# A change to a kernel

A Trainium2 kernel in raw Bass for eight cores. Each change is traced through the code before it is run; then its result is given, and at the end why.

## The inputs

From the reference program:

~~~python
kernel_name = 'mk_seq_preln_d1_jaxref_2048_846929'
def setup_inputs(seed: int = 0):
    np.random.seed(seed)
    _w = jnp.asarray
    def _L0_attn_setup():
        import jax, jax.numpy as jnp
        import numpy as np
        B, T, D, S = (4, 4096, 2048, 2048)
        EPS = 1e-05
        def _rmsnorm(x, w, eps):
            var = jnp.mean(jnp.square(x), axis=-1, keepdims=True)
            return x * jax.lax.rsqrt(var + eps) * w
        def _linear_scan(f, z):
            def step(h, fz):
                f_t, z_t = fz
                h = f_t * h + z_t
                return (h, h)
            h0 = jnp.zeros((f.shape[0], f.shape[2]), dtype=f.dtype)
            fT = jnp.swapaxes(f, 0, 1)
            zT = jnp.swapaxes(z, 0, 1)
            _, hs = jax.lax.scan(step, h0, (fT, zT))
            return jnp.swapaxes(hs, 0, 1)
        key = jax.random.key(seed)
        ks = jax.random.split(key, 10)
        sd = 1.0 / np.sqrt(D)
        ss = 1.0 / np.sqrt(S)
        return {'x': jax.random.normal(ks[0], (B, T, D), dtype=jnp.float32), 'rms_w': jnp.ones((D,), dtype=jnp.float32), 'Wf_w': jax.random.uniform(ks[1], (S, D), minval=-sd, maxval=sd, dtype=jnp.float32), 'Wf_b': jax.random.uniform(ks[2], (S,), minval=-sd, maxval=sd, dtype=jnp.float32), 'Wzg_w': jax.random.uniform(ks[3], (S, D), minval=-sd, maxval=sd, dtype=jnp.float32), 'Wz_w': jax.random.uniform(ks[4], (S, D), minval=-sd, maxval=sd, dtype=jnp.float32), 'Wga_w': jax.random.uniform(ks[5], (S, D), minval=-sd, maxval=sd, dtype=jnp.float32), 'Wgb_w': jax.random.uniform(ks[6], (S, D), minval=-sd, maxval=sd, dtype=jnp.float32), 'Wout_w': jax.random.uniform(ks[7], (D, S), minval=-ss, maxval=ss, dtype=jnp.float32), 'Wout_b': jax.random.uniform(ks[8], (D,), minval=-ss, maxval=ss, dtype=jnp.float32)}
    _L0_attn_in = _L0_attn_setup()
    def _L0_ffn_setup():
        import jax, jax.numpy as jnp
        import numpy as np
        TOPK = 2
        key = jax.random.key(seed)
        ks = jax.random.split(key, 6)
        B, T, H, S, r, ad = (2, 4096, 2048, 32, 16, 32)
        h = jax.random.normal(ks[0], (B, T, H), dtype=jnp.float32)
        Wr = jax.random.normal(ks[1], (S, H), dtype=jnp.float32) * 0.02
        U = jax.random.normal(ks[2], (S, H, r), dtype=jnp.float32) * 0.02
        V = jax.random.normal(ks[3], (S, r, H), dtype=jnp.float32) * 0.02
        attr = jax.random.normal(ks[4], (S, ad), dtype=jnp.float32) * 0.02
        Wa = jax.random.normal(ks[5], (1, ad), dtype=jnp.float32) * 0.02
        return {'h': h, 'Wr': Wr, 'U': U, 'V': V, 'attr': attr, 'Wa': Wa}
    _L0_ffn_in = _L0_ffn_setup()
    _d = {
        "L0_attn_x": _L0_attn_in["x"],
        "L0_attn_rms_w": _L0_attn_in["rms_w"],
        "L0_attn_Wf_w": _L0_attn_in["Wf_w"],
        "L0_attn_Wf_b": _L0_attn_in["Wf_b"],
        "L0_attn_Wzg_w": _L0_attn_in["Wzg_w"],
        "L0_attn_Wz_w": _L0_attn_in["Wz_w"],
        "L0_attn_Wga_w": _L0_attn_in["Wga_w"],
        "L0_attn_Wgb_w": _L0_attn_in["Wgb_w"],
        "L0_attn_Wout_w": _L0_attn_in["Wout_w"],
        "L0_attn_Wout_b": _L0_attn_in["Wout_b"],
        "L0_ffn_Wr": _L0_ffn_in["Wr"],
        "L0_ffn_U": _L0_ffn_in["U"],
        "L0_ffn_V": _L0_ffn_in["V"],
        "L0_ffn_attr": _L0_ffn_in["attr"],
        "L0_ffn_Wa": _L0_ffn_in["Wa"],
    }
    _x0 = _d["L0_attn_x"]
    _d["L0_attn_x"] = jax.random.normal(jax.random.fold_in(jax.random.key(seed), 1), (8, 2048, 2048), dtype=_x0.dtype)
    del _x0
    return _d
~~~

## The kernel

This version passes the check below. Parts that the changes do not touch are left out, as marked.

~~~python
import numpy as np
from contextlib import ExitStack
import concourse.bass as bass
import concourse.mybir as mybir
from concourse.bass_utils import run_bass_kernel_spmd
F32 = mybir.dt.float32
BF16 = mybir.dt.bfloat16
AF = mybir.ActivationFunctionType
ALU = mybir.AluOpType
AX = mybir.AxisListType
EPS = 1e-5
D = T = S = 2048
NE, R, AD = 32, 16, 32
KD = 16
NC = 16
NJ = 8
H = 512
GA, GB, ZG, Z, F = range(5)
A11, S3, A12, A22, S1, S2, S4 = range(7)
B11, T4, B21, B22, T1, T2, T3 = range(7)
BANK_A, BANK_D, BANK_B, BANK_C = range(4)
PRODUCTS = (("P1", A11, B11, BANK_A), ("P6", S2, T2, BANK_D), ("P7", S3, T3, BANK_B),
            ("P5", S1, T1, BANK_C), ("P2", A12, B21, BANK_A), ("P4", A22, T4, BANK_B),
            ("P3", S4, B22, BANK_C))
BANK_OF = {"11": BANK_A, "22": BANK_D, "21": BANK_B, "12": BANK_C}
STEPS = [(p, b, sc) for p, b in ((GA, 0), (GB, 0), (ZG, 0), (GA, 1), (GB, 1), (ZG, 1), (Z, 0), (Z, 1), (F, 0), (F, 1))
# ... lines 27 to 41 stand in the diff
    return 4 * ((g + 1) % 2)
def quarter(step):
    return str(step[1] + 1) + str(step[2] + 1)
def tr_bank(c):
    return 4 + 2 * (c % 2)
def dve_blocks(c):
    return 8 * (c % 2)
class Signal:
    def __init__(self, sem, known, step=1):
        self.sem, self.known, self.step = sem, known, step
        self.n = 0
        self.table = {}
    def mark(self, *key):
        self.n += self.step
        self.table[key] = self.n
        return self.step
    def at(self, *key):
        return self.known[key] if self.known else self.step
def build_program():
    return emit_program(emit_program({})[1])[0]
def emit_program(tables):
    nc = bass.Bass("TRN2", target_bir_lowering=False)
    x_h = nc.dram_tensor("x", [T, D], F32, kind="ExternalInput")
    wp_h = nc.dram_tensor("wp", [5 * NJ * 128, 4096], F32, kind="ExternalInput")
    wo_h = nc.dram_tensor("wo", [4 * 128, KD * 512], F32, kind="ExternalInput")
    u_h = nc.dram_tensor("u", [128, KD * 512], F32, kind="ExternalInput")
# ... lines 68 to 75 left out
    out_h = nc.dram_tensor("out", [T, D], F32, kind="ExternalOutput")
# ... lines 77 to 81 left out
    E = es.enter_context
    aop = E(nc.sbuf_tensor("aop", [128, 2 * 7 * 8 * H], BF16))
    wset = E(nc.sbuf_tensor("wset", [128, 3 * 7 * 1024], BF16))
    cu = E(nc.sbuf_tensor("cu", [128, 6 * H], F32))
# ... lines 86 to 88 left out
    fh = E(nc.sbuf_tensor("fh", [128, 4 * 1024], BF16))
    idbf = E(nc.sbuf_tensor("idbf", [128, 128], BF16))
    rmsw = E(nc.sbuf_tensor("rmsw_s", [128, KD], F32))
    wfb = E(nc.sbuf_tensor("wfb_s", [128, KD], F32))
    wr_sb = E(nc.sbuf_tensor("wr_sb", [128, KD * NE], BF16))
# ... lines 94 to 97 left out
    stats = E(nc.sbuf_tensor("stats", [128, 2 * 24], F32))
    lnp = E(nc.sbuf_tensor("lnp", [128, NC * 12], F32))
    l2 = E(nc.sbuf_tensor("l2", [128, 2 * 8], F32))
    rt = E(nc.sbuf_tensor("rt", [128, 2 * 16], F32))
    top8 = E(nc.sbuf_tensor("top8", [128, 2 * 8], F32))
    zap = E(nc.sbuf_tensor("zap", [128, 2 * NE], F32))
    msk = E(nc.sbuf_tensor("msk", [128, 2 * NE], F32))
    pexp = E(nc.sbuf_tensor("pexp", [128, 2 * NE], F32))
    g0 = E(nc.sbuf_tensor("g0", [128, 2 * NE], F32))
    junk = E(nc.sbuf_tensor("junk", [128, 2 * NE], F32))
    ps = [E(nc.psum_tensor(f"ps{i}", [128, 512], F32)) for i in range(8)]
# ... lines 109 to 127 left out
    u_sb = aop1[:, 8192:16384]
    v_sb = aop1[:, 16384:24576]
    h2t = [aop0[:, 24576:26624], aop0[:, 26624:28672]]
    x1 = [aop1[:, 24576:28672].bitcast(F32), cu[:, 0:2048], wset[:, 17408:21504].bitcast(F32),
# ... lines 132 to 134 left out
    h2 = [wset[:, 4096:6144], wset[:, 11264:13312]]
    gu = [wset[:, 6144:6656], wset[:, 6656:7168]]
    xin2 = [wset[:, 7168:11264].bitcast(F32), fh[:].bitcast(F32)]
    gut = [cu[:, 2048:2304].bitcast(BF16), cu[:, 2304:2560].bitcast(BF16)]
    psb = [p[:].bitcast(BF16) for p in ps]
    sc_ps = ps[7][:, 0:NE]
    gut_ps = psb[7][:, 512:1024]
# ... lines 142 to 153 left out
    uv_ld = [signal(f"uv_ld{n}", 16) for n in range(2)]
    b_ld = signal("b_ld", 16)
    g_ld = [signal(f"g_ld{b}", 16) for b in range(2)]
    x2_ld = [signal(f"x2_ld{b}", 16) for b in range(2)]
    out_st = [signal(f"out_st{b}", 16) for b in range(4)]
    pe_aw = signal("pe_aw")
    pe_tr = signal("pe_tr")
    pe_prod = signal("pe_prod")
    pe_wout = signal("pe_wout")
    pe_h2t = signal("pe_h2t")
    pe_route = signal("pe_route")
    pe_v = signal("pe_v")
# ... lines 166 to 172 left out
    act_ln2 = signal("act_ln2")
    act_route = signal("act_route")
# ... lines 175 to 179 left out
    dve_gate = signal("dve_gate")
    dve_x1 = signal("dve_x1")
    dve_ln2 = signal("dve_ln2")
    dve_route = signal("dve_route")
    dve_out = signal("dve_out")
# ... lines 185 to 189 left out
                e.wait_ge(pe_prod.sem, pe_prod.at(LAST[m - 3], "P3"))
# ... lines 191 to 196 left out
            e.wait_ge(act_ln.sem, act_ln.at("shift", c))
# ... lines 198 to 201 left out
        e.dma_start(out=idbf[:], in_=id_h[:, :]).then_inc(idbf_ld.sem, idbf_ld.mark("all"))
# ... lines 203 to 210 left out
                e.dma_start(out=wr_sb[:], in_=wr_h[:, :]).then_inc(wr_ld.sem, wr_ld.mark("all"))
# ... lines 212 to 218 left out
                e.dma_start(out=vb_h[:, :], in_=v_h[:, :]).then_inc(cast_st.sem, cast_st.mark("all"))
    def sync_program(e):
# ... lines 221 to 228 left out
        for j in range(NJ - 1):
            for i in range(2):
                for b in range(2):
                    e.wait_ge(dve_gate.sem, dve_gate.at(j, i, "gated", b))
# ... lines 233 to 235 left out
        for b in range(2):
            e.wait_ge(g_st[b].sem, g_st[b].at(NJ - 2))
        e.wait_ge(pe_prod.sem, pe_prod.at(LAST[NSET - 3], "P3"))
        load_g(e, 0)
        e.wait_ge(dve_gate.sem, dve_gate.at(NJ - 1, Z, 1, "12"))
        e.dma_start(out=bout, in_=woutb_h[:, :].to_broadcast([128, D])).then_inc(b_ld.sem, b_ld.mark("all"))
        e.wait_ge(pe_prod.sem, pe_prod.at(LAST[NSET - 2], "P3"))
        load_x2(e, 0)
        e.wait_ge(pe_prod.sem, pe_prod.at(NG - 1, "P3"))
        e.dma_start(out=wo_sb[3], in_=wob_h[384:512, :]).then_inc(wo_ld[3].sem, wo_ld[3].mark("all"))
        e.dma_start(out=u_sb, in_=ub_h[:, :]).then_inc(uv_ld[0].sem, uv_ld[0].mark("all"))
        e.wait_ge(dve_gate.sem, dve_gate.at(NJ - 1, 1, "gated", 1))
        load_x2(e, 1)
        load_g(e, 1)
        e.dma_start(out=v_sb, in_=vb_h[:, :]).then_inc(uv_ld[1].sem, uv_ld[1].mark("all"))
        for c in range(NC):
            if c + 2 < NC:
                e.wait_ge(dve_x1.sem, dve_x1.at(c, 3))
                load_x2(e, c + 2)
            if c % 2 == 1 and c // 2 + 2 < 8:
                e.wait_ge(pe_wout.sem, pe_wout.at(c, 3))
                if c == 3:
                    for b in range(2, 4):
                        e.wait_ge(g_st[b].sem, g_st[b].at(NJ - 2))
                load_g(e, c // 2 + 2)
# ... lines 261 to 267 stand in the diff
        e.dma_start(out=xin2[c % 2], in_=x_h[c * 128:(c + 1) * 128, :]
                    ).then_inc(x2_ld[c % 2].sem, x2_ld[c % 2].mark(c))
    def load_g(e, q):
        e.dma_start(out=gin[q % 2], in_=gs_h[q * 128:(q + 1) * 128, :]
                    ).then_inc(g_ld[q % 2].sem, g_ld[q % 2].mark(q))
    def store_out(e, c):
        e.wait_ge(dve_out.sem, dve_out.at(c, 3))
        e.dma_start(out=out_h[c * 128:(c + 1) * 128, :], in_=x1[c % 4]
                    ).then_inc(out_st[c % 4].sem, out_st[c % 4].mark(c))
    def wait_evac(e, c):
        if dve_blocks(c):
            e.wait_ge(dve_ev.sem, dve_ev.at(c))
        e.wait_ge(act_ev.sem, act_ev.at(c, KD - 1))
    def tensor_program(e):
        def transpose_x(c):
# ... lines 283 to 285 left out
            for k in range(KD):
                ins = e.transpose(psb[tr_bank(c) + k // 8][:, (k % 8) * 128:(k % 8 + 1) * 128],
                                  xn0[c % 3][:, k * 128:(k + 1) * 128], idbf[:])
            ins.then_inc(pe_tr.sem, pe_tr.mark(c))
        def step(h):
            p, b, sc = STEPS[h]
            if b == 0 and sc == 0:
# ... lines 293 to 295 left out
            elif h == 0:
                e.wait_ge(act_aw.sem, act_aw.at("all"))
            out = ps[step_bank(h)][:]
            for k in range(KD):
                ins = e.matmul(out, w_op(p, ((B11, T4), (B21, B22))[k // 8][sc])[:, (k % 8) * 128:(k % 8 + 1) * 128],
                               a_op(0, ((A11, A12), (S3, A22))[b][k // 8])[:, (k % 8) * H:(k % 8 + 1) * H],
                               start=(k == 0), stop=(k == KD - 1))
            ins.then_inc(pe_prod.sem, pe_prod.mark("step", p, b, sc))
        def product(g, name, op, wop, bank):
# ... lines 305 to 307 left out
            for kk in range(8):
                ins = e.matmul(out, w_op(m, wop)[:, kk * 128:(kk + 1) * 128],
# ... lines 310 to 324 left out
        e.wait_ge(const_ld.sem, const_ld.at("all"))
        e.matmul(ps[0][:, 0:NE], wat[:, :], attrt[:, :], start=True, stop=True
                 ).then_inc(pe_aw.sem, pe_aw.mark("all"))
        e.wait_ge(idbf_ld.sem, idbf_ld.at("all"))
# ... lines 329 to 337 left out
        for g in range(NG):
            j, p, i = GROUPS[g]
            m = SET_OF[g]
            for name, op, wop, bank in PRODUCTS:
                if name == "P1":
                    e.wait_ge(w_ld[m % 3].sem, w_ld[m % 3].at(m))
                    if g == 0:
                        wait_evac(e, NC - 2)
                        wait_evac(e, NC - 1)
                    bank_free(g, "11")
                elif name == "P6":
# ... lines 349 to 352 left out
                elif name == "P7":
# ... lines 354 to 357 left out
                elif name == "P5":
                    bank_free(g, "12")
                elif name == "P2":
                    e.wait_ge(act_c1.sem, act_c1.at(g))
                elif name == "P4":
                    e.wait_ge(dve_tsum.sem, dve_tsum.at(m, "T4"))
                    e.wait_ge(dve_u.sem, dve_u.at(g, "u3"))
                elif name == "P3":
                    if g in (0, 5):
                        e.wait_ge(dve_ssum.sem, dve_ssum.at(i, "S4"))
# ... lines 368 to 426 stand in the diff
            e.wait_ge(g_ld[(c // 2) % 2].sem, g_ld[(c // 2) % 2].at(c // 2))
        e.wait_ge(act_bias.sem, act_bias.at(c, n))
        gt = gin[(c // 2) % 2]
        for k in range(KD):
            if k == KD - 2 and n == 0 and c in (0, 8):
                e.wait_ge(dve_gate.sem, dve_gate.at(NJ - 1, c // 8, "gated", 1))
            if k < KD - 2:
                tokens = gt[:, k * 256 + (c % 2) * 128:k * 256 + (c % 2 + 1) * 128]
            else:
                tokens = state_of(og, c // 8, k - KD + 2)[:, (c % 8) * 128:(c % 8 + 1) * 128]
            ins = e.matmul(ps[n][:], tokens,
                           wo_sb[n][:, k * 512:(k + 1) * 512], start=False, stop=(k == KD - 1),
                           skip_group_check=True)
        ins.then_inc(pe_wout.sem, pe_wout.mark(c, n))
    def scalar_program(e):
        def scale_of(c):
            w = lnp[:, c * 12:(c + 1) * 12]
            e.wait_ge(dve_ln.sem, dve_ln.at("stat", c))
            e.activation(w[:, 4:6], w[:, 2:4], AF.Ln).then_inc(act_ln.sem, act_ln.mark("ln", c))
            e.wait_ge(act_ln.sem, act_ln.at("ln", c))
            e.activation(w[:, 6:8], w[:, 4:6], AF.Exp, scale=-0.5).then_inc(act_ln.sem, act_ln.mark("rs", c))
            e.wait_ge(act_ln.sem, act_ln.at("rs", c))
            e.activation(w[:, 9:11], w[:, 6:8], AF.Identity, scale=w[:, 11:12]
                         ).then_inc(act_ln.sem, act_ln.mark("shift", c))
        def evac_of(c):
            i, half, t0 = c // 8, (c // 4) % 2, (c % 4) * 128
            e.wait_ge(pe_tr.sem, pe_tr.at(c))
            for k in range(dve_blocks(c), KD):
                dst = a_op(i, (A11, A12, S3, A22)[2 * half + k // 8])
                e.activation(dst[:, (k % 8) * H + t0:(k % 8) * H + t0 + 128],
                             psb[tr_bank(c) + k // 8][:, (k % 8) * 128:(k % 8 + 1) * 128], AF.Identity,
                             scale=rmsw[:, k:k + 1]).then_inc(act_ev.sem, act_ev.mark(c, k))
        def bias_of(c, n):
            if c > 0:
                e.wait_ge(dve_x1.sem, dve_x1.at(c - 1, n))
            e.activation(ps[n][:], bout[:, n * 512:(n + 1) * 512], AF.Identity,
                         bias=lnp[:, c * 12 + 9:c * 12 + 10]).then_inc(act_bias.sem, act_bias.mark(c, n))
        def gate_of(j, p, i, q, bank):
            if p == F:
                blk = 2 * j + int(q[1]) - 1
                if (j, i) != (0, 0):
                    jp, ip = (j, 0) if i else (j - 1, 1)
                    e.wait_ge(dve_gate.sem, dve_gate.at(jp, ip, "scan", int(q[1]) - 1))
# ... lines 470 to 472 left out
            if p == ZG:
                e.wait_ge(dve_gate.sem, dve_gate.at(j, GB, i, q))
            elif j > 0:
                e.wait_ge(dve_gate.sem, dve_gate.at(j - 1, Z, i, q))
            elif i == 1:
                e.wait_ge(pe_tr.sem, pe_tr.at(NC - 1))
            e.activation(block_of(sg, i, q), bank[:], AF.Silu if p == GA else AF.Sigmoid
                         ).then_inc(act_gate.sem, act_gate.mark(j, p, i, q))
        def group_gate(g, q):
            if q == "11":
                e.wait_ge(pe_prod.sem, pe_prod.at(g, "P2"))
            else:
                e.wait_ge(dve_u.sem, dve_u.at(g, q))
            gate_of(*GROUPS[g], q, ps[base_of(g) + BANK_OF[q]])
        for dst, src in ((rmsw[:], rmsw_h), (wfb[:], wfb_h), (attrt[:], attrt_h), (wat[:], wat_h)):
            e.dma_start(out=dst, in_=src[:, :]).then_inc(const_ld.sem, const_ld.mark("all"))
        e.wait_ge(pe_aw.sem, pe_aw.at("all"))
        e.activation(awb[:], ps[0][:, 0:NE], AF.Sigmoid).then_inc(act_aw.sem, act_aw.mark("all"))
        e.wait_ge(const_ld.sem, const_ld.at("all"))
        e.activation(junk[:, 0:1], rmsw[:, 0:1], AF.Exp)
# ... lines 493 to 496 left out
        for h in range(NS):
            if 5 + h < NC:
                scale_of(5 + h)
            p, b, sc = STEPS[h]
            if p in (GA, ZG, F):
                e.wait_ge(pe_prod.sem, pe_prod.at("step", p, b, sc))
                gate_of(0, p, 0, quarter(STEPS[h]), ps[step_bank(h)])
            if 4 + h < NC:
                evac_of(4 + h)
        for g in range(NG):
            gates = GROUPS[g][1] in (GA, ZG, F)
            e.wait_ge(pe_prod.sem, pe_prod.at(g, "P1"))
# ... lines 509 to 567 stand in the diff
            st = stats[:, (c % 2) * 24:(c % 2 + 1) * 24]
            x = xin0[c % 6]
            e.wait_ge(x_ld[c % 6].sem, x_ld[c % 6].at(c))
            for q in range(4):
                e.bn_stats(st[:, 6 * q:6 * q + 6], x[:, q * 512:(q + 1) * 512]
                           ).then_inc(dve_ln.sem, dve_ln.mark("bns", c, q))
            e.wait_ge(dve_ln.sem, dve_ln.n)
            e.bn_aggr(w[:, 0:2], st).then_inc(dve_ln.sem, dve_ln.mark("aggr", c))
            e.wait_ge(dve_ln.sem, dve_ln.n)
            e.tensor_scalar(w[:, 3:4], w[:, 1:2], 1.0 + EPS, EPS * EPS, ALU.mult, ALU.add
                            ).then_inc(dve_ln.sem, dve_ln.mark("var", c))
            e.tensor_scalar_add(w[:, 2:3], w[:, 1:2], EPS).then_inc(dve_ln.sem, dve_ln.mark("var1", c))
            e.tensor_scalar_mul(w[:, 11:12], w[:, 0:1], -1.0).then_inc(dve_ln.sem, dve_ln.mark("stat", c))
        def evac_of(c):
# ... lines 582 to 586 left out
            e.tensor_tensor(dst, psb[tr_bank(c)].rearrange("p (k t) -> p k t", k=8),
                            rmsw[:, 0:8].rearrange("p (k o) -> p k o", o=1).to_broadcast([128, 8, 128]),
                            ALU.mult).then_inc(dve_ev.sem, dve_ev.mark(c))
        def s_sums_12(i):
            wait_evac(e, 8 * i + 6)
            wait_evac(e, 8 * i + 7)
            e.wait_ge(pool_xn.sem, pool_xn.at(NC - 1))
# ... lines 594 to 599 left out
        def s_sums_34(i):
            if i == 0:
                e.wait_ge(pe_prod.sem, pe_prod.at("step", F, 1, 1))
# ... lines 603 to 627 left out
        def group_gate(g, q):
            if q == "11":
                e.wait_ge(pe_prod.sem, pe_prod.at(g, "P2"))
            else:
                e.wait_ge(dve_u.sem, dve_u.at(g, q))
            gate_of(*GROUPS[g], q, ps[base_of(g) + BANK_OF[q]])
# ... lines 634 to 650 left out
                e.wait_ge(const_ld.sem, const_ld.at("all"))
            if c >= 2:
                evac_of(c - 1)
        for h in range(NS):
            if 5 + h < NC:
                stats_of(5 + h)
            p, b, sc = STEPS[h]
# ... lines 658 to 669 left out
        for g in range(NG):
# ... lines 671 to 676 left out
            e.wait_ge(pe_prod.sem, pe_prod.at(g, "P6"))
            e.wait_ge(act_c1.sem, act_c1.at(g))
            e.tensor_tensor(u2, bank_d[:], c1, ALU.add).then_inc(dve_u.sem, dve_u.mark(g, "u2"))
            e.wait_ge(pe_prod.sem, pe_prod.at(g, "P7"))
            e.wait_ge(dve_u.sem, dve_u.at(g, "u2"))
            e.tensor_tensor(u3, bank_b[:], u2, ALU.add).then_inc(dve_u.sem, dve_u.mark(g, "u3"))
            e.wait_ge(pe_prod.sem, pe_prod.at(g, "P5"))
            e.wait_ge(dve_u.sem, dve_u.at(g, "u3"))
            e.tensor_tensor(bank_d[:], bank_c[:], u3, ALU.add).then_inc(dve_u.sem, dve_u.mark(g, "22"))
            if after:
                scan(jp, ip, 1)
            if p in (GB, Z):
                group_gate(g, "22")
                group_gate(g, "11")
            if g in SUMS_IN:
                t_sums(SUMS_IN[g])
            e.wait_ge(pe_prod.sem, pe_prod.at(g, "P4"))
            e.tensor_tensor(bank_b[:], bank_b[:], u2, ALU.add).then_inc(dve_u.sem, dve_u.mark(g, "21"))
            if p in (GB, Z):
                group_gate(g, "21")
            if after:
                gated(jp, ip, 0)
            e.wait_ge(pe_prod.sem, pe_prod.at(g, "P3"))
            e.tensor_tensor(bank_c[:], bank_c[:], u2, ALU.add).then_inc(dve_u.sem, dve_u.mark(g, "12"))
            if p in (GB, Z):
                group_gate(g, "12")
            if after:
                gated(jp, ip, 1)
            if g == 2:
                s_sums_34(0)
            if p == F:
                scan(j, i, 0)
        lnp3 = lnp[:].rearrange("p (c w) -> p c w", w=12)
        e.tensor_scalar_add(lnp3[:, :, 8:9], lnp3[:, :, 6:7], 1.0).then_inc(dve_ln.sem, dve_ln.mark("one"))
        scan(NJ - 1, 1, 1)
# ... lines 712 to 742 stand in the diff
        e.wait_ge(dve_ln2.sem, dve_ln2.n)
        if c >= 2:
            e.wait_ge(act_ln2.sem, act_ln2.at("h2", c - 2))
        e.bn_aggr(w[:, 0:2], st).then_inc(dve_ln2.sem, dve_ln2.mark("aggr", c))
        e.wait_ge(dve_ln2.sem, dve_ln2.n)
        e.tensor_scalar_add(w[:, 2:3], w[:, 1:2], EPS).then_inc(dve_ln2.sem, dve_ln2.mark("var", c))
        e.tensor_scalar_mul(w[:, 6:7], w[:, 0:1], -1.0).then_inc(dve_ln2.sem, dve_ln2.mark("stat", c))
        e.wait_ge(act_ln2.sem, act_ln2.at("shift", c))
        if c >= 2:
            e.wait_ge(pe_h2t.sem, pe_h2t.at(c - 2))
        e.tensor_scalar(h2[c % 2][:, 1024:2048], x1[c % 4][:, 1024:2048], w[:, 4:5], w[:, 5:6],
                        ALU.mult, ALU.add).then_inc(dve_ln2.sem, dve_ln2.mark("h2", c))
    def h2t_half(e, c):
        e.wait_ge(pe_h2t.sem, pe_h2t.at(c))
        if c >= 2:
            e.wait_ge(pe_route.sem, pe_route.at(c - 2, "hu"))
        e.tensor_copy(h2t[c % 2][:, 0:1024], psb[4]).then_inc(dve_ln2.sem, dve_ln2.mark("h2t", c))
    def route_head(e, c):
        b = c % 2
        r = rt[:, b * 16:(b + 1) * 16]
        t8, zp, mk = top8[:, b * 8:(b + 1) * 8], zap[:, b * NE:(b + 1) * NE], msk[:, b * NE:(b + 1) * NE]
        e.wait_ge(pe_route.sem, pe_route.at(c, "sc"))
        e.max(out=t8, in_=sc_ps).then_inc(dve_route.sem, dve_route.mark(c, "max"))
        e.wait_ge(dve_route.sem, dve_route.n)
        e.tensor_scalar_mul(r[:, 0:1], t8[:, 0:1], -1.0).then_inc(dve_route.sem, dve_route.mark(c, "negm"))
        e.memset(t8[:, 2:8], -1e30).then_inc(dve_route.sem, dve_route.mark(c, "two"))
        e.wait_ge(dve_route.sem, dve_route.n)
        e.match_replace(out=zp, in_to_replace=t8, in_values=sc_ps, imm_value=-1e30
                        ).then_inc(dve_route.sem, dve_route.mark(c, "zap"))
        e.wait_ge(dve_route.sem, dve_route.n)
        e.tensor_tensor(mk, zp, sc_ps, ALU.not_equal).then_inc(dve_route.sem, dve_route.mark(c, "msk"))
    def route_tail(e, c):
        b = c % 2
        r = rt[:, b * 16:(b + 1) * 16]
        mk, px, gg, jk = (t[:, b * NE:(b + 1) * NE] for t in (msk, pexp, g0, junk))
        e.wait_ge(dve_route.sem, dve_route.n)
        e.wait_ge(act_route.sem, act_route.at(c, "exp"))
        e.scalar_tensor_tensor(gg, px, 1.0, mk, ALU.mult, ALU.mult, accum_out=r[:, 2:3]
                               ).then_inc(dve_route.sem, dve_route.mark(c, "g0"))
        e.wait_ge(dve_route.sem, dve_route.n)
        e.scalar_tensor_tensor(jk, gg, 1.0, awb[:], ALU.mult, ALU.mult, accum_out=r[:, 3:4]
                               ).then_inc(dve_route.sem, dve_route.mark(c, "gaw"))
        e.scalar_tensor_tensor(r[:, 4:5], r[:, 1:2], 1e-8, r[:, 2:3], ALU.mult, ALU.add
                               ).then_inc(dve_route.sem, dve_route.mark(c, "den"))
        e.wait_ge(dve_route.sem, dve_route.n)
        e.reciprocal(r[:, 5:6], r[:, 4:5]).then_inc(dve_route.sem, dve_route.mark(c, "rec"))
        e.wait_ge(dve_route.sem, dve_route.n)
        e.tensor_scalar(r[:, 6:7], r[:, 3:4], r[:, 5:6], 0.2, ALU.mult, ALU.mult
                        ).then_inc(dve_route.sem, dve_route.mark(c, "gate"))
        e.wait_ge(dve_route.sem, dve_route.n)
        e.tensor_scalar(r[:, 7:8], r[:, 6:7], 0.9, r[:, 5:6], ALU.add, ALU.mult
                        ).then_inc(dve_route.sem, dve_route.mark(c, "rf"))
        e.wait_ge(dve_route.sem, dve_route.n)
        e.wait_ge(pe_route.sem, pe_route.at(c, "hu"))
        if c >= 2:
            e.wait_ge(pe_route.sem, pe_route.at(c - 2, "gut"))
        e.scalar_tensor_tensor(gu[b].rearrange("p (e r) -> p e r", r=R),
                               ps[6][:].rearrange("p (e r) -> p e r", r=R), r[:, 7:8],
                               gg.rearrange("p (e o) -> p e o", o=1).to_broadcast([128, NE, R]),
                               ALU.mult, ALU.mult).then_inc(dve_route.sem, dve_route.mark(c, "gu"))
    def add_v(e, c):
# ... lines 804 to 810 stand in the diff
        block.scalar(scalar_program)
        block.sync(sync_program)
        block.tensor(tensor_program)
        block.vector(vector_program)
    return nc, {name: s.table for name, s in signals.items()}
def host_layouts(ins):
    order = ("Wga_w", "Wgb_w", "Wzg_w", "Wz_w", "Wf_w")
    f32 = lambda name: np.asarray(ins[name], dtype=np.float32)
    wp = np.empty((NJ, 5, 128, 2, 2, 8, 128), dtype=np.float32)
    for pr, name in enumerate(order):
        W = f32(f"L0_attn_{name}").reshape(NJ, 2, 128, 2, 8, 128)
        wp[:, pr] = W.transpose(0, 5, 3, 1, 4, 2)
    wp = wp.reshape(5 * NJ * 128, 4096)
    wo = np.ascontiguousarray(f32("L0_attn_Wout_w").reshape(4, 512, KD, 128).transpose(0, 3, 2, 1)
                              ).reshape(4 * 128, KD * 512)
    u = np.ascontiguousarray(f32("L0_ffn_U").transpose(1, 0, 2).reshape(KD, 128, NE * R).transpose(1, 0, 2)
                             ).reshape(128, KD * NE * R)
    v = np.ascontiguousarray(f32("L0_ffn_V").reshape(4, 128, D).transpose(1, 0, 2)).reshape(128, 4 * D)
    wr = np.ascontiguousarray(f32("L0_ffn_Wr").T.reshape(KD, 128, NE).transpose(1, 0, 2)).reshape(128, KD * NE)
    rmsw = np.ascontiguousarray(f32("L0_attn_rms_w").reshape(KD, 128).T)
    wfb = np.ascontiguousarray(f32("L0_attn_Wf_b").reshape(KD, 128).T)
    woutb = np.ascontiguousarray(f32("L0_attn_Wout_b").reshape(1, D))
# ... lines 833 to 850 left out
~~~

## The check

Each version is built for the chip and then run in the instruction-level simulator with its race detector on. The run must end, and the outputs must be finite and agree with the reference within bounds. A version can fail by a data race, a semaphore race, a deadlock, NaN or inf, wrong values, a read of memory that it has not written, or a refusal by the build. The simulator fills memory that was never written with NaN and refuses most reads of bytes that still belong to an earlier tile.

## Change 1, to the kernel above

~~~diff
--- before.py
+++ after.py
@@ -27,15 +27,17 @@
          for sc in range(2)]
 NS = len(STEPS)
 GROUPS = [(0, p, 1) for p in range(5)]
-GROUPS += [(j, p, i) for j in range(1, NJ) for p in range(5) for i in range(2)]
+GROUPS += [(j, p, i) for j in range(1, NJ)
+           for p, i in ((GA, 0), (GA, 1), (GB, 0), (GB, 1), (ZG, 0), (ZG, 1), (Z, 0), (F, 0), (Z, 1), (F, 1))]
 NG = len(GROUPS)
 WHEN = {key: g for g, key in enumerate(GROUPS)}
 SET_OF = [5 + g if j == 0 else 5 * j + 5 + p for g, (j, p, i) in enumerate(GROUPS)]
 NSET = SET_OF[-1] + 1
 FIRST = {m: SET_OF.index(m) for m in range(5, NSET)}
 LAST = {m: NG - 1 - SET_OF[::-1].index(m) for m in range(5, NSET)}
-SUMS_IN = {FIRST[m] - (1 if m <= 10 else 2): m for m in range(6, NSET)}
-V_BANK = (6, 4, 5, 6)
+SUMS_IN = {FIRST[m] - (1 if m <= 10 or m % 5 == F else 2): m for m in range(6, NSET)}
+def v_bank(c, n):
+    return n if c >= NC - 3 else (6, 4, 5, 6)[n]
 def step_bank(h):
     return 2 * ((h // 2) % 2) + h % 2
 def base_of(g):
@@ -261,7 +263,11 @@
             if c >= 2:
                 store_out(e, c - 2)
         store_out(e, NC - 2)
-        store_out(e, NC - 1)
+        for n in range(4):
+            e.wait_ge(dve_out.sem, dve_out.at(NC - 1, n))
+            e.dma_start(out=out_h[(NC - 1) * 128:NC * 128, n * 512:(n + 1) * 512],
+                        in_=x1[(NC - 1) % 4][:, n * 512:(n + 1) * 512]
+                        ).then_inc(out_st[(NC - 1) % 4].sem, out_st[(NC - 1) % 4].mark(NC - 1))
         for c in range(NC - 4, NC):
             e.wait_ge(out_st[c % 4].sem, out_st[c % 4].at(c))
     def load_x2(e, c):
@@ -368,59 +374,84 @@
                     e.wait_ge(dve_u.sem, dve_u.at(g, "22"))
                 product(g, name, op, wop, bank)
         e.wait_ge(wr_ld.sem, wr_ld.at("all"))
-        for c in range(NC + 2):
+        def transpose_gu(c):
+            e.wait_ge(dve_route.sem, dve_route.at(c, "gu"))
+            for k in range(4):
+                ins = e.transpose(gut_ps[:, k * 128:(k + 1) * 128], gu[c % 2][:, k * 128:(k + 1) * 128], idbf[:])
+            ins.then_inc(pe_route.sem, pe_route.mark(c, "gut"))
+        def v_of(c, ns):
+            e.wait_ge(act_route.sem, act_route.at(c, "gut"))
+            for n in ns:
+                if c == NC - 3:
+                    e.wait_ge(dve_x1.sem, dve_x1.at(NC - 1, n))
+                elif c > NC - 3:
+                    e.wait_ge(dve_out.sem, dve_out.at(c - 1, n))
+                elif n == 3:
+                    e.wait_ge(dve_out.sem, dve_out.at(c, 0))
+                for k in range(4):
+                    ins = e.matmul(ps[v_bank(c, n)][:], gut[c % 2][:, k * 128:(k + 1) * 128],
+                                   v_sb[:, k * D + n * 512:k * D + (n + 1) * 512],
+                                   start=(k == 0), stop=(k == 3))
+                ins.then_inc(pe_v.sem, pe_v.mark(c, n))
+        def transpose_h2(c, v):
+            e.wait_ge(act_ln2.sem, act_ln2.at("h2", c))
+            e.wait_ge(dve_ln2.sem, dve_ln2.at("h2", c))
+            if v >= 0:
+                e.wait_ge(dve_out.sem, dve_out.at(v, 1))
+            for k in range(KD):
+                if k == 8 and v >= 0:
+                    e.wait_ge(dve_out.sem, dve_out.at(v, 2))
+                ins = e.transpose(psb[4 + k // 8][:, (k % 8) * 128:(k % 8 + 1) * 128],
+                                  h2[c % 2][:, k * 128:(k + 1) * 128], idbf[:])
+            ins.then_inc(pe_h2t.sem, pe_h2t.mark(c))
+        def scores_and_u(c, v):
+            e.wait_ge(dve_ln2.sem, dve_ln2.at("h2t", c))
+            e.wait_ge(act_ln2.sem, act_ln2.at("h2t", c))
+            if v >= 0:
+                e.wait_ge(dve_out.sem, dve_out.at(v, 3))
+            ht = h2t[c % 2]
+            for k in range(KD):
+                ins = e.matmul(sc_ps, ht[:, k * 128:(k + 1) * 128], wr_sb[:, k * NE:(k + 1) * NE],
+                               start=(k == 0), stop=(k == KD - 1))
+            ins.then_inc(pe_route.sem, pe_route.mark(c, "sc"))
+            for k in range(KD):
+                ins = e.matmul(ps[6][:], ht[:, k * 128:(k + 1) * 128], u_sb[:, k * 512:(k + 1) * 512],
+                               start=(k == 0), stop=(k == KD - 1))
+            ins.then_inc(pe_route.sem, pe_route.mark(c, "hu"))
+        for c in range(NC - 1):
             wout(e, c, 0)
-            if 2 <= c:
-                e.wait_ge(dve_route.sem, dve_route.at(c - 2, "gu"))
-                for k in range(4):
-                    ins = e.transpose(gut_ps[:, k * 128:(k + 1) * 128],
-                                      gu[c % 2][:, k * 128:(k + 1) * 128], idbf[:])
-                ins.then_inc(pe_route.sem, pe_route.mark(c - 2, "gut"))
+            if c >= 2:
+                transpose_gu(c - 2)
             wout(e, c, 1)
-            if 2 <= c:
-                if c == 2:
-                    e.wait_ge(uv_ld[1].sem, uv_ld[1].at("all"))
-                e.wait_ge(act_route.sem, act_route.at(c - 2, "gut"))
-                for n in range(4):
-                    if n == 3:
-                        e.wait_ge(dve_out.sem, dve_out.at(c - 2, 0))
-                    for k in range(4):
-                        ins = e.matmul(ps[V_BANK[n]][:], gut[c % 2][:, k * 128:(k + 1) * 128],
-                                       v_sb[:, k * D + n * 512:k * D + (n + 1) * 512],
-                                       start=(k == 0), stop=(k == 3))
-                    ins.then_inc(pe_v.sem, pe_v.mark(c - 2, n))
-            if 1 <= c <= NC:
-                e.wait_ge(act_ln2.sem, act_ln2.at("h2", c - 1))
-                e.wait_ge(dve_ln2.sem, dve_ln2.at("h2", c - 1))
-                if c >= 2:
-                    e.wait_ge(dve_out.sem, dve_out.at(c - 2, 1))
-                for k in range(KD):
-                    if k == 8 and c >= 2:
-                        e.wait_ge(dve_out.sem, dve_out.at(c - 2, 2))
-                    ins = e.transpose(psb[4 + k // 8][:, (k % 8) * 128:(k % 8 + 1) * 128],
-                                      h2[(c - 1) % 2][:, k * 128:(k + 1) * 128], idbf[:])
-                ins.then_inc(pe_h2t.sem, pe_h2t.mark(c - 1))
+            if c == 2:
+                e.wait_ge(uv_ld[1].sem, uv_ld[1].at("all"))
+            if c >= 2:
+                v_of(c - 2, range(4))
+            if c >= 1:
+                transpose_h2(c - 1, c - 2)
             wout(e, c, 2)
-            if 1 <= c <= NC:
-                if c == 1:
-                    e.wait_ge(uv_ld[0].sem, uv_ld[0].at("all"))
-                e.wait_ge(dve_ln2.sem, dve_ln2.at("h2t", c - 1))
-                e.wait_ge(act_ln2.sem, act_ln2.at("h2t", c - 1))
-                if c >= 2:
-                    e.wait_ge(dve_out.sem, dve_out.at(c - 2, 3))
-                ht = h2t[(c - 1) % 2]
-                for k in range(KD):
-                    ins = e.matmul(sc_ps, ht[:, k * 128:(k + 1) * 128], wr_sb[:, k * NE:(k + 1) * NE],
-                                   start=(k == 0), stop=(k == KD - 1))
-                ins.then_inc(pe_route.sem, pe_route.mark(c - 1, "sc"))
-                for k in range(KD):
-                    ins = e.matmul(ps[6][:], ht[:, k * 128:(k + 1) * 128], u_sb[:, k * 512:(k + 1) * 512],
-                                   start=(k == 0), stop=(k == KD - 1))
-                ins.then_inc(pe_route.sem, pe_route.mark(c - 1, "hu"))
+            if c == 1:
+                e.wait_ge(uv_ld[0].sem, uv_ld[0].at("all"))
+            if c >= 1:
+                scores_and_u(c - 1, c - 2)
             wout(e, c, 3)
+        wout(e, NC - 1, 0)
+        transpose_gu(NC - 3)
+        wout(e, NC - 1, 1)
+        transpose_h2(NC - 2, NC - 4)
+        wout(e, NC - 1, 2)
+        wout(e, NC - 1, 3)
+        scores_and_u(NC - 2, NC - 4)
+        v_of(NC - 3, range(4))
+        transpose_h2(NC - 1, NC - 4)
+        transpose_gu(NC - 2)
+        v_of(NC - 2, range(1))
+        scores_and_u(NC - 1, NC - 4)
+        v_of(NC - 2, range(1, 3))
+        transpose_gu(NC - 1)
+        v_of(NC - 2, range(3, 4))
+        v_of(NC - 1, range(4))
     def wout(e, c, n):
-        if c >= NC:
-            return
         if c == 0:
             e.wait_ge(wo_ld[n].sem, wo_ld[n].at("all"))
         if c % 2 == 0 and n == 0:
@@ -509,59 +540,78 @@
             if g >= 2:
                 e.wait_ge(dve_u.sem, dve_u.at(g - 2, "u2"))
             e.activation(c_u(g, 0), ps[base_of(g) + BANK_A][:], AF.Identity).then_inc(act_c1.sem, act_c1.mark(g))
-            if g == NG - 1:
+            if g == NG - 2:
                 for n in range(3):
                     if n == 0:
                         e.wait_ge(cast_st.sem, cast_st.at("all"))
-                        e.wait_ge(pe_prod.sem, pe_prod.at(NG - 2, "P3"))
+                        e.wait_ge(pe_prod.sem, pe_prod.at(NG - 3, "P3"))
                     e.dma_start(out=wo_sb[n], in_=wob_h[n * 128:(n + 1) * 128, :]
                                 ).then_inc(wo_ld[n].sem, wo_ld[n].mark("all"))
             if gates:
-                for q in ("22", "11", "21", "12"):
-                    group_gate(g, q)
-            if g == NG - 1:
-                e.wait_ge(b_ld.sem, b_ld.at("all"))
-                for n in range(4):
-                    bias_of(0, n)
-        for c in range(NC + 2):
-            if 1 <= c <= NC:
-                w = l2[:, ((c - 1) % 2) * 8:((c - 1) % 2 + 1) * 8]
-                e.wait_ge(dve_ln2.sem, dve_ln2.at("stat", c - 1))
-                e.activation(w[:, 3:4], w[:, 2:3], AF.Ln).then_inc(act_ln2.sem, act_ln2.mark("ln", c - 1))
-                e.wait_ge(act_ln2.sem, act_ln2.at("ln", c - 1))
-                e.activation(w[:, 4:5], w[:, 3:4], AF.Exp, scale=-0.5
-                             ).then_inc(act_ln2.sem, act_ln2.mark("rs", c - 1))
-                e.wait_ge(act_ln2.sem, act_ln2.at("rs", c - 1))
-                e.activation(w[:, 5:6], w[:, 6:7], AF.Identity, scale=w[:, 4:5]
-                             ).then_inc(act_ln2.sem, act_ln2.mark("shift", c - 1))
-                e.wait_ge(act_ln2.sem, act_ln2.at("shift", c - 1))
-                if c >= 3:
-                    e.wait_ge(pe_h2t.sem, pe_h2t.at(c - 3))
-                e.activation(h2[(c - 1) % 2][:, 0:1024], x1[(c - 1) % 4][:, 0:1024], AF.Identity,
-                             bias=w[:, 5:6], scale=w[:, 4:5]).then_inc(act_ln2.sem, act_ln2.mark("h2", c - 1))
+                group_gate(g, "22")
+                group_gate(g, "11")
+                if g == NG - 1:
+                    e.wait_ge(b_ld.sem, b_ld.at("all"))
+                    for q in ("22", "11", "21", "12"):
+                        e.wait_ge(dve_gate.sem, dve_gate.at(NJ - 1, Z, 1, q))
+                    for n in range(4):
+                        bias_of(0, n)
+                group_gate(g, "21")
+                group_gate(g, "12")
+        def h2_of(c):
+            w = l2[:, (c % 2) * 8:(c % 2 + 1) * 8]
+            e.wait_ge(dve_ln2.sem, dve_ln2.at("stat", c))
+            e.activation(w[:, 3:4], w[:, 2:3], AF.Ln).then_inc(act_ln2.sem, act_ln2.mark("ln", c))
+            e.wait_ge(act_ln2.sem, act_ln2.at("ln", c))
+            e.activation(w[:, 4:5], w[:, 3:4], AF.Exp, scale=-0.5).then_inc(act_ln2.sem, act_ln2.mark("rs", c))
+            e.wait_ge(act_ln2.sem, act_ln2.at("rs", c))
+            e.activation(w[:, 5:6], w[:, 6:7], AF.Identity, scale=w[:, 4:5]
+                         ).then_inc(act_ln2.sem, act_ln2.mark("shift", c))
+            e.wait_ge(act_ln2.sem, act_ln2.at("shift", c))
             if c >= 2:
-                e.wait_ge(pe_route.sem, pe_route.at(c - 2, "gut"))
-                e.activation(gut[c % 2], gut_ps, AF.Identity
-                             ).then_inc(act_route.sem, act_route.mark(c - 2, "gut"))
-            if 1 <= c < NC:
+                e.wait_ge(pe_h2t.sem, pe_h2t.at(c - 2))
+            e.activation(h2[c % 2][:, 0:1024], x1[c % 4][:, 0:1024], AF.Identity,
+                         bias=w[:, 5:6], scale=w[:, 4:5]).then_inc(act_ln2.sem, act_ln2.mark("h2", c))
+        def gut_of(c):
+            e.wait_ge(pe_route.sem, pe_route.at(c, "gut"))
+            if c >= 2:
+                e.wait_ge(pe_v.sem, pe_v.at(c - 2, 3))
+            e.activation(gut[c % 2], gut_ps, AF.Identity).then_inc(act_route.sem, act_route.mark(c, "gut"))
+        def h2t_of(c):
+            e.wait_ge(pe_h2t.sem, pe_h2t.at(c))
+            if c >= 2:
+                e.wait_ge(pe_route.sem, pe_route.at(c - 2, "hu"))
+            e.activation(h2t[c % 2][:, 1024:2048], psb[5], AF.Identity
+                         ).then_inc(act_ln2.sem, act_ln2.mark("h2t", c))
+        def exp_of(c):
+            r = rt[:, (c % 2) * 16:(c % 2 + 1) * 16]
+            e.wait_ge(dve_route.sem, dve_route.at(c, "msk"))
+            e.activation(pexp[:, (c % 2) * NE:(c % 2 + 1) * NE], sc_ps, AF.Exp,
+                         bias=r[:, 0:1], accum_out=r[:, 1:2]).then_inc(act_route.sem, act_route.mark(c, "exp"))
+        for c in range(NC - 1):
+            if c >= 1:
+                h2_of(c - 1)
+            if c >= 2:
+                gut_of(c - 2)
+            if c >= 1:
                 bias_of(c, 3)
-            if c + 1 < NC:
-                bias_of(c + 1, 0)
-                bias_of(c + 1, 1)
-            if 1 <= c <= NC:
-                e.wait_ge(pe_h2t.sem, pe_h2t.at(c - 1))
-                if c >= 3:
-                    e.wait_ge(pe_route.sem, pe_route.at(c - 3, "hu"))
-                e.activation(h2t[(c - 1) % 2][:, 1024:2048], psb[5], AF.Identity
-                             ).then_inc(act_ln2.sem, act_ln2.mark("h2t", c - 1))
-            if c + 1 < NC:
-                bias_of(c + 1, 2)
-            if 1 <= c <= NC:
-                r = rt[:, ((c - 1) % 2) * 16:((c - 1) % 2 + 1) * 16]
-                e.wait_ge(dve_route.sem, dve_route.at(c - 1, "msk"))
-                e.activation(pexp[:, ((c - 1) % 2) * NE:((c - 1) % 2 + 1) * NE], sc_ps, AF.Exp,
-                             bias=r[:, 0:1], accum_out=r[:, 1:2]
-                             ).then_inc(act_route.sem, act_route.mark(c - 1, "exp"))
+            bias_of(c + 1, 0)
+            bias_of(c + 1, 1)
+            if c >= 1:
+                h2t_of(c - 1)
+            bias_of(c + 1, 2)
+            if c >= 1:
+                exp_of(c - 1)
+        h2_of(NC - 2)
+        gut_of(NC - 3)
+        bias_of(NC - 1, 3)
+        h2t_of(NC - 2)
+        h2_of(NC - 1)
+        exp_of(NC - 2)
+        h2t_of(NC - 1)
+        gut_of(NC - 2)
+        exp_of(NC - 1)
+        gut_of(NC - 1)
     def vector_program(e):
         def stats_of(c):
             w = lnp[:, c * 12:(c + 1) * 12]
@@ -712,31 +762,47 @@
         gated(NJ - 1, 1, 0)
         gated(NJ - 1, 1, 1)
         e.wait_ge(dve_ln.sem, dve_ln.at("one"))
-        for c in range(NC + 2):
-            for n in range(4):
-                if c < NC:
-                    cols = slice(n * 512, (n + 1) * 512)
-                    st = stats[:, (c % 2) * 24:(c % 2 + 1) * 24]
-                    if n == 0:
-                        e.wait_ge(x2_ld[c % 2].sem, x2_ld[c % 2].at(c))
-                        if c >= 4:
-                            e.wait_ge(out_st[c % 4].sem, out_st[c % 4].at(c - 4))
-                    e.wait_ge(pe_wout.sem, pe_wout.at(c, n))
-                    e.scalar_tensor_tensor(x1[c % 4][:, cols], xin2[c % 2][:, cols],
-                                           lnp[:, c * 12 + 8:c * 12 + 9], ps[n][:], ALU.mult, ALU.add
-                                           ).then_inc(dve_x1.sem, dve_x1.mark(c, n))
-                    e.wait_ge(dve_x1.sem, dve_x1.at(c, n))
-                    e.bn_stats(st[:, 6 * n:6 * n + 6], x1[c % 4][:, cols]
-                               ).then_inc(dve_ln2.sem, dve_ln2.mark("bns", c, n))
-                if n == 1 and c >= 2:
-                    add_v(e, c - 2)
-                if n == 1 and 1 <= c <= NC:
-                    h2t_half(e, c - 1)
-                if n == 2 and 1 <= c <= NC:
-                    route_head(e, c - 1)
-                    route_tail(e, c - 1)
-            if c < NC:
-                norm2(e, c)
+        def x1_of(c, n):
+            cols = slice(n * 512, (n + 1) * 512)
+            st = stats[:, (c % 2) * 24:(c % 2 + 1) * 24]
+            if n == 0:
+                e.wait_ge(x2_ld[c % 2].sem, x2_ld[c % 2].at(c))
+                if c >= 4:
+                    e.wait_ge(out_st[c % 4].sem, out_st[c % 4].at(c - 4))
+            e.wait_ge(pe_wout.sem, pe_wout.at(c, n))
+            e.scalar_tensor_tensor(x1[c % 4][:, cols], xin2[c % 2][:, cols],
+                                   lnp[:, c * 12 + 8:c * 12 + 9], ps[n][:], ALU.mult, ALU.add
+                                   ).then_inc(dve_x1.sem, dve_x1.mark(c, n))
+            e.wait_ge(dve_x1.sem, dve_x1.at(c, n))
+            e.bn_stats(st[:, 6 * n:6 * n + 6], x1[c % 4][:, cols]
+                       ).then_inc(dve_ln2.sem, dve_ln2.mark("bns", c, n))
+        for c in range(NC - 1):
+            x1_of(c, 0)
+            x1_of(c, 1)
+            if c >= 2:
+                add_v(e, c - 2)
+            if c >= 1:
+                h2t_half(e, c - 1)
+            x1_of(c, 2)
+            if c >= 1:
+                route_head(e, c - 1)
+                route_tail(e, c - 1)
+            x1_of(c, 3)
+            norm2(e, c)
+        x1_of(NC - 1, 0)
+        x1_of(NC - 1, 1)
+        h2t_half(e, NC - 2)
+        x1_of(NC - 1, 2)
+        x1_of(NC - 1, 3)
+        norm2(e, NC - 1)
+        route_head(e, NC - 2)
+        route_tail(e, NC - 2)
+        h2t_half(e, NC - 1)
+        add_v(e, NC - 3)
+        route_head(e, NC - 1)
+        route_tail(e, NC - 1)
+        add_v(e, NC - 2)
+        add_v(e, NC - 1)
     def norm2(e, c):
         st = stats[:, (c % 2) * 24:(c % 2 + 1) * 24]
         w = l2[:, (c % 2) * 8:(c % 2 + 1) * 8]
@@ -804,7 +870,7 @@
         for n in range(4):
             cols = slice(n * 512, (n + 1) * 512)
             e.wait_ge(pe_v.sem, pe_v.at(c, n))
-            e.tensor_tensor(x1[c % 4][:, cols], x1[c % 4][:, cols], ps[V_BANK[n]][:], ALU.add
+            e.tensor_tensor(x1[c % 4][:, cols], x1[c % 4][:, cols], ps[v_bank(c, n)][:], ALU.add
                             ).then_inc(dve_out.sem, dve_out.mark(c, n))
     with es, nc.Block() as block:
         block.gpsimd(pool_program)
~~~

### Trace

1. Hunks in order.
 - `GROUPS` for j >= 1 ends Z0, F0, Z1, F1. `SUMS_IN` offsets change for F sets. `v_bank(c, n)` gives banks 0-3 for c >= 13.
 - Sync: the last chunk is stored in four column pieces on `out_st[3]`.
 - TensorE: the chunk loop is split into helpers, runs c = 0..14, and gets a hand-ordered tail.
 - ScalarE: the `wo_sb[0..2]` load moves to g == NG-2, `bias_of(0, n)` moves inside F1's gates, and a tail is added.
 - VectorE: helper `x1_of` and a tail. `add_v` uses `v_bank`.

2. Group arithmetic. NG = 5 + 70 = 75. For j = 1, g = 5..14 carry sets 10,10,11,11,12,12,13,14,13,14. So FIRST[13]=11, LAST[13]=13, FIRST[14]=12, LAST[14]=14. `SET_OF[-1]` is 44, so NSET stays 45. `SUMS_IN`: 0:6, 1:7, 2:8, 3:9, 4:10, 5:11, 7:12, 9:13, 11:14, 13:15, 15:16, 17:17. No key collides, so no set loses its sums.

3. Can a weight slot be overwritten early, now that two sets interleave? Loads wait on `pe_prod.at(LAST[m - 3], "P3")`. Set 16 (slot 1) waits for g=13 and its sums run in g=15. Set 17 waits for g=14, with sums in g=17. Set 14 waits for LAST[11]=8, with sums in g=11, and is first used at g=12. Set 44: load after g=68, sums in 71, use at 72. LAST stays increasing, so the load order neither blocks nor overwrites a live slot.

4. Does the F gate chain still close? F1 on ScalarE waits for `dve_gate.at(j, 0, "scan", b)`. `scan(j, i, 0)` closes the F0 group; `scan(jp, ip, 1)` runs under `after` in a following group. The definition of `after`, `jp`, `ip` is in lines left out. If it follows the previous group being F, it fires in Z1, before F1. The z and state buffers and `bank_free` are left out as well. The printed lines show no conflict: `sg` is per i, and GA waits for Z of the same i.

5. Final groups: 71 Z0, 72 F0, 73 Z1, 74 F1. `wo_sb[0..2]` now loads at g=73 after `pe_prod.at(NG - 3, "P3")`, which is F0, the last i=0 group. The placement of `wo_sb` is left out; `u_sb`, `v_sb` and `h2t` suggest the i=0 half of `aop`. Group 73 and 74 read only i=1 operands, so the earlier load matches. `xin2[0]`, columns 7168:11264, lies in slot 1, set 43; sync waits on LAST[43], now 73. That follows the new order by itself.

6. `bias_of(0, n)` writes banks 0-3 inside g=74. base_of(74) = 4*(75%2) = 4 and base_of(73) = 0. Are group 73's readers finished? The added loop waits for `dve_gate.at(NJ - 1, Z, 1, q)` for all four q, which are the last reads of those banks. `wout` adds with start=False: the products of group 73 left the bits set, so the bias is accumulated onto. Could `b_ld` hang here? Sync loads `bout` after the Z1 "12" gate, which needs nothing of ScalarE's g=74 work. Closed; F1's "21" and "12" gates follow.

7. Main loop, trips c=0, 1, 2, 14. c=0: only `wout` on TensorE and biases for chunk 1 on ScalarE. c=1: `transpose_h2(0, -1)`, no `dve_out` wait. c=2: gu(0), V(0), h2(1), scores(1): the old order. c=14: V(12) still uses banks 6,4,5,6, and `n == 3` waits for `dve_out(12, 0)`. The removed trips 15..17 are replaced by the tail.

8. Tail, hang check.
 - TensorE: wout(15,0), gu(13), wout(15,1), h2(14), wout(15,2), wout(15,3), scores(14), V(13), h2(15), gu(14), V(14,0), scores(15), V(14,1..2), gu(15), V(14,3), V(15).
 - ScalarE: h2(14), gut(13), bias(15,3), h2t(14), h2(15), exp(14), h2t(15), gut(14), exp(15), gut(15).
 - VectorE: x1(15,0..1), h2t(14), x1(15,2..3), norm2(15), route(14), h2t(15), add_v(13), route(15), add_v(14), add_v(15).
 wout(15,3) needs bias(15,3), behind gut(13), which needs TensorE's gu(13), already issued. norm2(15) waits for shift(15) in h2_of(15), which precedes exp(14). Route(14) needs exp(14) and scores(14). V(14,0) needs gut(14), behind h2t(15), which needs h2(15) transposed earlier, and `dve_out(13,0)`, whose V(13) is earlier. scores(15) needs both h2t(15) halves. gu(15) needs exp(15), behind gut(14). V(15,n) waits for `dve_out(14, n)`, which needs V(14,n), issued before. Every wait points backward.

9. PSUM banks in the tail.
 - Banks 0-3: V(13,n) waits for `dve_x1(15,n)`, the last reader; V(14,n) for `dve_out(13,n)`; V(15,n) for `dve_out(14,n)`.
 - Banks 4, 5: h2(14) waits for `dve_out(12,1)` and `(12,2)`; h2(15) follows scores(14), which waited for both h2t(14) copies.
 - Bank 6: scores(14) waits for `dve_out(12,3)`; scores(15) follows the gu(14) wait.
 - Bank 7: gu(14) follows V(13)'s wait for gut(13) and the gu(14) wait; scores(15) follows V(14,0)'s wait for gut(14); gu(15) follows gu(15) on VectorE, which needs exp(15).

10. One bank 7 pair lacks a direct wait: scores(14) comes before V(13), so `act_route.at(13, "gut")` has not been waited for when `sc_ps` is written, and gut_of(13) reads the same bank. Is it ordered? scores(14) waits for `act_ln2.at("h2t", 14)`. ScalarE issues gut_of(13), then bias(15,3), then h2t_of(14). The Trainium skill's PSUM page calls the ScalarE queue strict FIFO, and engine-attached increments fire on instruction completion. It does not spell out that a later activation's completion covers an earlier read, and the skill's VectorE page warns of pipelining for same-engine data. Here a full activation (bias) lies between, and h2t_of(14)'s 1024-column copy finishes long afterwards. The order is well supported, resting on in-order completion; a small residual risk stays.

11. SBUF reuse in the tail. `gut[1]` for 15: the new `pe_v.at(c - 2, 3)` wait covers V(13). `gu[0]` for 14: gut(12) waited for. `h2[1]` for 15: both writers wait for `pe_h2t.at(13)`. `h2t` writes wait for `pe_route.at(c-2, "hu")`. `l2` slot 1 waits for act h2(13). `x1[3]` for 15 waits for `out_st[3].at(11)` = 48; sync stores chunk 11 at its c=13, before that is needed.

12. Stores of chunk 15: marks 64, 80, 96, 112, with the table keeping 112; the final wait is for the full sum, so partial arrivals cannot meet it. Each piece waits for `dve_out(15,n)`. The loop's `store_out` for 13 and the following 14 keep their order, and chunk 14's wait precedes them on sync.

13. Cumulative counts: every signal here except the DMA ones has one producing engine, and the two emissions follow the same order, so `at` values match the marks despite the permuted tail (`pe_route` gut/sc/hu, `act_route` exp/gut). `dve_route.n` and `dve_ln2.n` are taken at the point of emission. No new operand kind appears, and no space is added.

14. Weighing: no fault is found on the printed lines. The riskiest access is the scores(14) write to bank 7 against gut_of(13), closed by ScalarE's queue order through `act_ln2.at("h2t", 14)`. The next risk is the left-out `after` and `bank_free` under the Z/F interleave. The forecast is a pass.

Verdict before the run: it passes the check (chance of passing: 82 in 100).

### Result

The version passed the check. It also gave the right result on a Trainium2 chip.

## Why change 1 passed

A near version failed with a data race:

~~~text
PsumBankConflict: PSUM bank conflict (core 0): PE WRITE(ps7) and the earlier Activation READ(ps7) both use PSUM bank 7, partitions 0-31, and nothing orders them: the earlier instruction is Activation instruction #690 and engine PE is only synchronized with Activation instructions through #689.
Prior Instruction I-1702 : ACT Activation out=[dt.bfloat16@cu_set+4096:[[6144, 128], [1, 512]]] in=[dt.bfloat16@ps7_set+512:[[1024, 128], [1, 512]], 0, 1, 0] func=ActivationFunctionType.Identity  update:S[act_route]++1
[cut]
~~~

From that version to this one:

~~~diff
--- before.py
+++ after.py
@@ -446,6 +446,7 @@
         transpose_h2(NC - 1, NC - 4)
         transpose_gu(NC - 2)
+        v_of(NC - 2, range(1))
         scores_and_u(NC - 1, NC - 4)
-        v_of(NC - 2, range(3))
+        v_of(NC - 2, range(1, 3))
         transpose_gu(NC - 1)
         v_of(NC - 2, range(3, 4))
~~~

Bank 7 holds both `sc_ps` (`ps[7][:, 0:NE]`) and `gut_ps`. The risky spot is the tail, where `scores_and_u(NC - 1, NC - 4)` writes `sc_ps` after `transpose_gu(NC - 2)` filled `gut_ps`, which ScalarE then reads in `gut_of(NC - 2)`. The waits inside `scores_and_u` cover `"h2t"` for chunk 15, and ScalarE issues `h2t_of(NC - 1)` before `gut_of(NC - 2)`, so they do not cover that read.

What orders it is `v_of(NC - 2, range(1))`, placed before the scores: its first line is `e.wait_ge(act_route.sem, act_route.at(c, "gut"))`. The near version lacked that call and put every piece of V(14) after the scores. Its message fits exactly: a PE write to ps7 against an Activation read of ps7 at +512 that updates `act_route`, with PE synchronized one instruction short (through #689, the read being #690). The printed part of the message does not name the PE instruction. The read fills `cu_set+4096`, which is `gut[0]`, an even chunk's, and in the tail that is chunk 14. ScalarE issues `h2t_of(NC - 1)` just before that read, and it is the last ScalarE instruction that the scores of chunk 15 wait for, so the write is the first score matmul of that chunk.

The rule, that two engines must not touch one bank and quadrant unordered, stands in the Trainium skill's PSUM page and in the message.

The trace in hindsight. The forecast was right. Step 9 decided it: "scores(15) follows V(14,0)'s wait for gut(14)" is the wait whose absence the near version reports. Step 14 ranked scores(14) against gut_of(13) as the riskiest access instead; that pair is ordered through `act_ln2.at("h2t", 14)`, and the pass settles step 10's doubt for the detector.

In step 9, "gu(15) follows gu(15) on VectorE, which needs exp(15)" is garbled but means the `dve_route` wait, and holds. In step 11, "`out_st[3].at(11)` = 48" is right for chunks 3, 7, 11, so it stands. In step 10, "Here a full activation (bias) lies between" is right: between gut_of(13) and h2t_of(14) that is `bias_of(NC - 1, 3)`, so it stands too. 

Steps 4 and 5 rested on left-out lines (`after`, `bank_free`, `wo_sb`).

To carry over. When a tail is reordered by hand and two PSUM views share a bank, find for each write the wait that covers the other engine's last read of the whole bank, and check that this wait is issued before the write.
